# A change to a kernel

A Trainium2 kernel in raw Bass. Each change is traced through the code before it is run; then its result is given, and at the end why.

## The inputs

From the reference program:

~~~python
kernel_name = 'mk_xattn_ffn_d1_seqx_r8_d83af4'
~~~

The reference program's inputs, by name, type and shape:

~~~text
x: float32 [64, 64, 256]
ctx_2048: float32 [64, 64, 256]
mask_BxS2_ik0: int32 [64, 64]
L0_xattn_Wq: float32 [256, 256]
L0_xattn_bq: float32 [256]
L0_xattn_Wk: float32 [256, 256]
L0_xattn_bk: float32 [256]
L0_xattn_Wv: float32 [256, 256]
L0_xattn_bv: float32 [256]
L0_xattn_Wo: float32 [256, 256]
L0_xattn_bo: float32 [256]
L0_xattn_ln_gamma: float32 [256]
L0_xattn_ln_beta: float32 [256]
L0_xattn_residual_scale: float32 []
L0_ffn_norm_w: float32 [256]
L0_ffn_w_gv: float32 [2048, 256]
L0_ffn_w_out: float32 [256, 1024]
~~~

## The kernel

This version passes the check below. Parts that the changes do not touch are left out, as marked.

~~~python
from contextlib import ExitStack
import numpy as np
import concourse.bass as bass
from concourse import mybir
ALU = mybir.AluOpType
ACT = mybir.ActivationFunctionType
AX = mybir.AxisListType
F32 = mybir.dt.float32
BF16 = mybir.dt.bfloat16
F32R = mybir.dt.float32r
I32 = mybir.dt.int32
P = 128
BATCH, SEQ, D = 64, 64, 256
HEADS, HD = 16, 16
HIDDEN = 1024
TOKENS = BATCH * SEQ
GROUP = 512
GROUPS = TOKENS // GROUP
TILES = GROUP // P
KC = D // P
HC = HIDDEN // P
HPC = HEADS // KC
VS = HD + 1
EPS = 1e-5
QB = 127.0
SCORE_CLIP = 50.0
EXP_HIGH = float(np.exp(np.float64(SCORE_CLIP)))
EXP_LOW = float(np.exp(np.float64(-SCORE_CLIP)))
PROBS_EPS = 1e-8
ROUND = 1.5 * 2.0 ** 23
Z_TURN_AT = 5
SCORE_BANK = (0, 1, 2)
WEIGH_BANK = (1, 2, 0, 1)
X_BANK, AV_BANK, Q_BANK, O_BANK, K_BANK, V_BANK = (2, 0), (2, 0), (1, 1), (2, 0), (2, 0), (1, 2)
def nth(step, per_step, i):
    return step * per_step + i + 1
def build_program(nc, x, ctxT, maskT, wqT, wkT, wvT, woT, bqc, bkc, bvc, bo, gamma, beta, rscale,
                  norm_w, wgvT, woutT, ident, out):
    stack = ExitStack()
    with stack:
        def sb(name, shape, dtype=F32):
            return stack.enter_context(nc.sbuf_tensor(name, shape, dtype))
        def sem(name):
            return stack.enter_context(nc.semaphore(name))
        w_q, w_k, w_v, w_o = (sb(n, [P, KC, D]) for n in ("w_q", "w_k", "w_v", "w_o"))
        w_q2, w_k2, w_v2 = ([sb(f"{n}_{part}", [P, KC, D], F32R) for part in ("high", "low")] for n in ("w_q", "w_k", "w_v"))
        w_gv8 = sb("w_gv8", [P, KC, 2 * HIDDEN], BF16)
        w_out8 = sb("w_out8", [P, HC, D], BF16)
        wraw = sb("wraw", [P, KC, 2 * HIDDEN])
        wraw2 = sb("wraw2", [P, HC, D])
        eye = sb("eye", [P, P])
        eye16 = sb("eye16", [P, P], BF16)
        ones = sb("ones", [P, P])
        bq_c, bk_c, bv_c = (sb(n, [P, KC]) for n in ("bq_c", "bk_c", "bv_c"))
        bv_rep = sb("bv_rep", [P, KC, P])
        bo_b, gamma_b, beta_b, norm_b = (sb(n, [P, D]) for n in ("bo_b", "gamma_b", "beta_b", "norm_b"))
# ... lines 57 to 61 left out
        wsum = sb("wsum", [P, 2])
        wscale = sb("wscale", [P, 2])
# ... lines 64 to 72 left out
        xh = sb("xh", [P, TILES, D])
# ... lines 74 to 80 left out
        xhT = sb("xhT", [P, KC, GROUP])
        ctx_2 = [sb(f"ctx_{part}", [P, KC, GROUP], F32R) for part in ("high", "low")]
        xhT_2 = [sb(f"xhT_{part}", [P, KC, GROUP], F32R) for part in ("high", "low")]
        qT = sb("qT", [P, KC, GROUP])
# ... lines 85 to 124 left out
        hq = sb("hq", [P, 2])
        hd = sb("hd", [P, 2])
        ht = wraw[:, 1, :].rearrange("p (b n) -> p b n", b=2)
        h8 = sb("h8", [P, 2, HIDDEN], BF16)
        h8T = sb("h8T", [P, HC, P], BF16)
        y_t = wraw2[:, TILES:2 * TILES, :]
        bank = [stack.enter_context(nc.psum_tensor(f"bank{i}", [P, GROUP], F32)) for i in range(3)]
        gv_ps = stack.enter_context(nc.psum_tensor("gv_ps", [P, 2, 2, GROUP], F32))
        ffn_ps = stack.enter_context(nc.psum_tensor("ffn_ps", [P, GROUP], F32))
        ffn16 = ffn_ps[:, :].bitcast(BF16)
        loaded_proj, loaded_rest, loaded_wffn = sem("loaded_proj"), sem("loaded_rest"), sem("loaded_wffn")
        x_loaded, ctx_loaded, xb_loaded = sem("x_loaded"), sem("ctx_loaded"), sem("xb_loaded")
        chain = sem("chain")
        wsum_ready, wtot_ready, wround_ready, wtern_ready = (sem(n) for n in ("wsum_ready", "wtot_ready", "wround_ready", "wtern_ready"))
        bvrep_ready, wobv_ready = sem("bvrep_ready"), sem("wobv_ready")
        pool_set, qbd_zeroed, vbd_set, eye16_ready = sem("pool_set"), sem("qbd_zeroed"), sem("vbd_set"), sem("eye16_ready")
        stats1_done, mv1_done, ve1_done, rstd1_done = (sem(n) for n in ("stats1_done", "mv1_done", "ve1_done", "rstd1_done"))
        xb_ready, xh_ready, xT_ready, xT_copied = sem("xb_ready"), sem("xh_ready"), sem("xT_ready"), sem("xT_copied")
        w_split, ctx_high, ctx_split, x_high, x_split = (sem(n) for n in ("w_split", "ctx_high", "ctx_split", "x_high", "x_split"))
        w_high = sem("w_high")
        q_ready, q_copied = sem("q_ready"), sem("q_copied")
# ... lines 146 to 150 left out
        weighed, zr_ready, av_ready = sem("weighed"), sem("zr_ready"), sem("av_ready")
# ... lines 152 to 169 left out
        N_PROJ, N_REST = 6, 8
        block = stack.enter_context(nc.Block())
        def steps(eng, first_step, step):
            first_step()
            with eng.Fori(1, GROUPS - 2) as k:
                step(k, True, True, True, True)
            step(GROUPS - 2, True, True, True, False)
            step(GROUPS - 1, True, True, False, False)
            step(GROUPS, False, True, False, False)
        def starts(k):
            return isinstance(k, int) and k == 0
        def low_part(queue, whole, parts, c, done):
            queue.tensor_tensor(parts[1][:, c, :], whole[:, c, :], parts[0][:, c, :].bitcast(F32), ALU.subtract).then_inc(done, 1)
        @block.sync
        def _(sp):
            def load_x(k):
                sp.dma_start(x_t[:, :, :], x_v[k]).then_inc(x_loaded, 16)
            def load_xb(k):
                sp.dma_start(xb[:, :, :], x_v[k]).then_inc(xb_loaded, 16)
            def load_ctx(k):
                for c in range(KC):
                    sp.dma_start(ctx_t[:, c, :], ctx_v[:, c, k, :]).then_inc(ctx_loaded, 16)
            sp.sem_inc(stored, 16 * TILES)
            load_x(0)
            sp.dma_start(eye[:, :], ident).then_inc(loaded_proj, 16)
            sp.dma_start(w_q[:, :, :], wqT.rearrange("(c p) n -> p c n", p=P)).then_inc(loaded_proj, 16)
            sp.dma_start(bq_c[:, :], bqc).then_inc(loaded_proj, 16)
            sp.dma_start(bk_c[:, :], bkc).then_inc(loaded_proj, 16)
            sp.dma_start(w_k[:, :, :], wkT.rearrange("(c p) n -> p c n", p=P)).then_inc(loaded_proj, 16)
            load_ctx(0)
            sp.dma_start(w_v[:, :, :], wvT.rearrange("(c p) n -> p c n", p=P)).then_inc(loaded_proj, 16)
            sp.dma_start(wraw[:, :, :], wgvT.rearrange("(c p) n -> p c n", p=P)).then_inc(loaded_wffn, 16)
            sp.dma_start(wraw2[:, :, :], woutT.rearrange("(c p) n -> p c n", p=P)).then_inc(loaded_wffn, 16)
            sp.dma_start(mask_i[:, :], maskT).then_inc(loaded_rest, 16)
            sp.dma_start(w_o[:, :, :], woT.rearrange("(c p) n -> p c n", p=P)).then_inc(loaded_rest, 16)
# ... lines 205 to 211 left out
            def spread_q(k, c):
                sp.wait_ge(q_copied, nth(k, KC, c))
                if c == 0 and starts(k):
                    sp.wait_ge(qbd_zeroed, 1)
                elif c == 0:
                    sp.wait_ge(scores_ready, nth(k - 1, 8, 7))
                for h in range(HPC):
                    sp.dma_start(q_bd[HD * h:HD * h + HD, c, h, :],
                                 qT[HD * h:HD * h + HD, c, :]).then_inc(q_spread[c], 16)
            def store(k, t):
                sp.wait_ge(y_ready, nth(k, TILES, t))
                sp.dma_start(out_v[k - 1][:, t, :], y_t[:, t, :]).then_inc(stored, 16)
# ... lines 224 to 243 left out
        def _(pool):
            def stand():
                pool.sem_inc(stood_pool, 1)
# ... lines 247 to 255 left out
            def ahead_norm(k):
                pool.wait_ge(mv1_done, nth(k, TILES, TILES - 1))
                nc.gpsimd.tensor_tensor(ve1[:, :], mv1[:, :, 1], c_eps[:, :], ALU.add).then_inc(ve1_done, 1)
                pool.wait_ge(ve1_done, nth(k, 1, 0))
                nc.gpsimd.tensor_tensor(rstd1[:, :], ve1[:, :], c_roots[:, 0, :], ALU.pow).then_inc(rstd1_done, 1)
                pool.wait_ge(rstd1_done, nth(k, 2, 0))
                nc.gpsimd.tensor_tensor(m_rstd1[:, :], mv1[:, :, 0], rstd1[:, :], ALU.mult).then_inc(rstd1_done, 1)
                pool.wait_ge(rstd1_done, nth(k, 2, 1))
                nc.gpsimd.tensor_tensor(neg_m_rstd1[:, :], m_rstd1[:, :], c_neg[:, :], ALU.mult).then_inc(norm1_ready, 1)
            def feed_scales(k):
                tt = nc.gpsimd.tensor_tensor
                pool.wait_ge(zscale_done, nth(k, 2, 0))
                tt(cg[:, :], zd[:, :], cs[:, :], ALU.mult).then_inc(cg_ready, 1)
                pool.wait_ge(cg_ready, nth(k, 1, 0))
                tt(cg_inv[:, :], cg[:, :], c_neg[:, :], ALU.pow).then_inc(floor_done, 1)
                tt(cgo[:, :], cg[:, :], c_out[:, :], ALU.mult).then_inc(floor_done, 1)
                pool.wait_ge(floor_done, nth(k, 3, 1))
                tt(h_floor[:, :], cg_inv[:, :], c_eps[:, :], ALU.mult).then_inc(floor_done, 1)
            def down_scale(k, t):
                c = slice(t % 2, t % 2 + 1)
                pool.wait_ge(hscale_done, nth(k, 2 * TILES, 2 * t))
                nc.gpsimd.tensor_tensor(hd[:, c], hm[:, c], cgo[:, t:t + 1], ALU.mult).then_inc(hd_ready, 1)
            def tops(k):
                if not starts(k):
                    pool.wait_ge(probs_ready, nth(k - 1, 6, 5))
                    pool.wait_ge(last_probs_ready, nth(k - 1, 2, 1))
                stand()
                nc.gpsimd.tensor_copy(top[:, :], top_all[:, bass.ds(k * TILES, TILES)]).then_inc(top_ready, 1)
            def clip_last(k):
                pool.wait_ge(top_ready, nth(k, 1, 0))
                for c in range(KC):
                    pool.wait_ge(exp_done, nth(k, 8, 6 + c))
                    stand()
                    p = probs[:, c * HPC:(c + 1) * HPC, TILES - 1, :]
                    nc.gpsimd.tensor_scalar(p, p, top[:, TILES - 1:TILES], EXP_LOW, ALU.min, ALU.max).then_inc(last_probs_ready, 1)
            def split_ctx(k):
                pool.wait_ge(ctx_high, nth(k, KC, 1))
                for c in range(KC):
                    low_part(nc.gpsimd, ctx_t, ctx_2, c, ctx_split)
            def split_x(k):
                pool.wait_ge(x_high, nth(k, KC, 1))
                for c in range(KC):
                    low_part(nc.gpsimd, xhT, xhT_2, c, x_split)
            def residual(k):
                pool.wait_ge(xb_loaded, 16 * (k + 1))
                stand()
                for t in range(TILES):
                    ins = nc.gpsimd.tensor_tensor(xb[:, t, :], xb[:, t, :], beta_b[:, :], ALU.add)
                ins.then_inc(xb_ready, 1)
            def out_norm(k):
                pool.wait_ge(mv2_done, nth(k, TILES, TILES - 1))
                stand()
                nc.gpsimd.tensor_scalar(ve2[:, :], mv2[:, :, 1], rs2[:, 0:1], EPS, ALU.mult, ALU.add).then_inc(ve2_done, 1)
                pool.wait_ge(ve2_done, nth(k, 1, 0))
                nc.gpsimd.tensor_tensor(rstd2[:, :], ve2[:, :], c_roots[:, 0, :], ALU.pow).then_inc(rstd2_ready, 1)
            def feed_norm(k):
                tt = nc.gpsimd.tensor_tensor
                pool.wait_ge(mv3_done, nth(k - 1, TILES, TILES - 1))
                stand()
                nc.gpsimd.tensor_scalar(sq3[:, 0, :], mv3[:, :, 1], 1.0, EPS, ALU.mult, ALU.add).then_inc(sq3_done, 1)
                for i in (1, 2):
                    nc.gpsimd.tensor_scalar(sq3[:, i, :], mv3[:, :, 1], 1.0 + EPS, EPS * EPS, ALU.mult, ALU.add).then_inc(sq3_done, 1)
                pool.wait_ge(sq3_done, nth(k - 1, 3, 2))
                tt(root3[:, :, :], sq3[:, :, :], c_roots[:, :, :], ALU.pow).then_inc(root3_done, 1)
# ... lines 320 to 322 left out
                tt(z_floor[:, :], root3[:, 2, :], c_epsq[:, :], ALU.mult)
                tt(cs[:, :], root3[:, 1, :], c_gv[:, :], ALU.mult).then_inc(norm3_ready, 1)
                tt(one_r1[:, :], root3[:, 0, :], ones[:, 0:TILES], ALU.add).then_inc(res_scale_ready, 1)
                tt(m_r1[:, :], root3[:, 0, :], mv3[:, :, 0], ALU.mult).then_inc(res_scale_ready, 1)
                pool.wait_ge(res_scale_ready, nth(k - 1, 3, 1))
                tt(neg_m_r1[:, :], m_r1[:, :], c_neg[:, :], ALU.mult).then_inc(res_scale_ready, 1)
            ahead_norm(0)
            nc.gpsimd.memset(q_bd[:, :, :, :], 0.0).then_inc(qbd_zeroed, 1)
# ... lines 331 to 356 left out
                    residual(k)
                if feed:
                    down_scale(k, 2)
                    down_scale(k, 3)
                if attend:
                    out_norm(k)
            def first_step():
                pool.wait_ge(bounds_ready, 1)
                tops(0)
                split_ctx(1)
                split_x(1)
                residual(0)
                ahead_norm(2)
                out_norm(0)
            steps(pool, first_step, step)
        @block.tensor
        def _(pe):
            for done, n in ((z8T_ready, 1), (gv_ready, 16), (h8T_ready, TILES), (y_ps_ready, TILES)):
                pe.sem_inc(done, n)
            def output_bias():
                pe.wait_ge(bvrep_ready, 1)
                for c in range(KC):
                    mm = nc.tensor.matmul(ffn_ps[:, 0:D], bv_rep[:, c, :], w_o[:, c, :], start=c == 0, stop=c == KC - 1)
                mm.then_inc(wobv_ready, 1)
            def weight_sums():
                pe.wait_ge(wsum_ready, 2)
                nc.tensor.matmul(gv_ps[:, 0, 0, 0:2], ones[:, :], wsum[:, :], start=True, stop=True).then_inc(wtot_ready, 1)
            def x_turn(k, c):
                if not starts(k):
                    pe.wait_ge(exp_done, nth(k - 1, 8, 5 + c))
                for t in range(TILES):
                    if c == 0:
                        pe.wait_ge(xh_ready, nth(k, TILES, t))
                    mm = nc.tensor.transpose(bank[X_BANK[c]][:, t * P:(t + 1) * P], xh[:, t, c * P:(c + 1) * P], eye[:, :])
                mm.then_inc(xT_ready, 1)
            def three_passes(where, still, moving, split=None):
                passes = [(i, a, b) for a, b in ((0, 0), (1, 0), (0, 1)) for i in range(KC)]
                for n, (i, a, b) in enumerate(passes):
                    if split is not None and b == 1:
                        pe.wait_ge(split, i + 1)
                    mm = nc.tensor.matmul(where, still(a, i), moving(b, i), start=n == 0, stop=n == len(passes) - 1)
                return mm
            def project(c, w, src, where, done, split=None):
                three_passes(where[:, :], lambda a, i: w[a][:, i, c * P:(c + 1) * P], lambda b, i: src[b][:, i, :], split).then_inc(done, 1)
            def q_project(k, c):
                if c == 0 and not starts(k):
                    pe.wait_ge(x_split, nth(k, KC, 1))
                if not starts(k) and c == 0:
                    pe.wait_ge(av_ready, nth(k - 1, TILES, 3))
                elif c == 1:
                    pe.wait_ge(q_copied, nth(k, KC, 0))
                if starts(k) and c == 0:
                    pe.wait_ge(x_high, KC)
                project(c, w_q2, xhT_2, bank[Q_BANK[c]], q_ready, x_split if starts(k) and c == 0 else None)
            def k_project(k, c):
                if c == 0:
                    pe.wait_ge(ctx_split, nth(k, KC, 1))
                if not starts(k):
                    pe.wait_ge(d_ready, nth(k - 1, TILES, 2 * c + 1))
                project(c, w_k2, ctx_2, bank[K_BANK[c]], k_ready)
            def v_project(k, half):
                if half == 1:
                    pe.wait_ge(k_copied, nth(k, KC, 0))
                else:
                    pe.wait_ge(q_copied, nth(k, KC, 1))
                for j in range(2):
                    t = 2 * half + j
                    mm = three_passes(bank[V_BANK[half]][:, j * D:(j + 1) * D],
                                      lambda a, i: ctx_2[a][:, i, t * P:(t + 1) * P], lambda b, i: w_v2[b][:, i, :])
                mm.then_inc(v_ready, 1)
            def scores(k, u):
                t, c = divmod(u, KC)
                if u == 0:
                    pe.wait_ge(k_copied, nth(k, KC, 1))
                if u < KC:
                    pe.wait_ge(q_spread[c], 16 * HPC * (k + 1))
                if u in (1, 2):
                    pe.wait_ge(v_copied, nth(k, 2, u - 1))
                if u >= 3:
                    pe.wait_ge(exp_done, nth(k, 8, u - 3))
                for e in range(2):
                    s = 2 * t + e
                    mm = nc.tensor.matmul(bank[SCORE_BANK[u % 3]][e * SEQ:(e + 1) * SEQ, :], kT[:, c, s * SEQ:(s + 1) * SEQ],
                                          q_bd[:, c, :, s * SEQ:(s + 1) * SEQ], start=True, stop=True)
                mm.then_inc(scores_ready, 1)
            def weigh(k, t, ahead):
                if t < 3:
                    pe.wait_ge(probs_ready, nth(k, 6, 2 * t + 1))
                else:
                    pe.wait_ge(last_probs_ready, nth(k, 2, 1))
                if t == 0:
                    pe.wait_ge(exp_done, nth(k, 8, 7))
                elif t < 3 and ahead:
                    pe.wait_ge(xT_copied, nth(k + 1, KC, t - 1))
                elif t == 3:
                    pe.wait_ge(av_ready, nth(k, TILES, 0))
                if t == 0:
                    pe.wait_ge(v_copied, nth(k, 2, 1))
                where = bank[WEIGH_BANK[t]][:, 0:2 * HPC * VS].rearrange("p (e h j) -> p e h j", e=2, h=HPC)
                for h in range(HPC):
                    for c in range(KC):
                        for half in range(2):
                            row = c * SEQ + half * 32
                            mm = nc.tensor.matmul(where[row:row + 32, :, h, :],
                                                  probs[:, c * HPC + h, t, half * 32:half * 32 + 32],
                                                  v_bd[:, t, c * HPC + h, :], start=True, stop=True, tile_position=(0, row))
                mm.then_inc(weighed, 1)
            def av_turn(k, half):
                pe.wait_ge(av_ready, nth(k, TILES, 2 * half + 1))
                for j in range(2):
                    t = 2 * half + j
                    for e in range(2):
                        where = bank[AV_BANK[half]][:, j * D:(j + 1) * D].rearrange("p (c e s) -> p e c s", c=KC, e=2)
                        mm = nc.tensor.transpose(where[:, e], av[:, t, e * HPC:(e + 1) * HPC, :].rearrange("p h d -> p (h d)"), eye[:, :])
                mm.then_inc(avT_ready, 1)
            def o_project(k, half):
                pe.wait_ge(avT_copied, nth(k, 2, half))
                for j in range(2):
                    t = 2 * half + j
                    for c in range(KC):
                        mm = nc.tensor.matmul(bank[O_BANK[half]][:, j * D:(j + 1) * D], avT[:, t, c, :], w_o[:, c, :],
                                              start=c == 0, stop=c == KC - 1)
                mm.then_inc(o_ready, 1)
            def z_turn(k):
                if isinstance(k, int) and k == 1 or not isinstance(k, int):
                    pe.wait_ge(wtern_ready, 3)
                    pe.wait_ge(eye16_ready, 1)
                pe.wait_ge(y_ready, nth(k - 1, TILES, TILES - 1))
                for c in range(KC):
                    for t in range(TILES):
                        if c == 0:
                            pe.wait_ge(z8_ready, nth(k, TILES, t))
                        mm = nc.tensor.transpose(ffn16[:, c * GROUP + t * P:c * GROUP + (t + 1) * P],
                                                 z8[:, t, c * P:(c + 1) * P], eye16[:, :])
                mm.then_inc(z8T_ready, 1)
            def gate_value(k, t):
                for half in range(2):
                    if t == 0 and half == 0:
                        pe.wait_ge(z8T_copied, nth(k, 1, 0))
                    n = 2 * t + half - 2
                    pe.wait_ge(h_ready, nth(k, 8, n) if n >= 0 else nth(k - 1, 8, 8 + n))
                    for part in (1, 0):
                        at = part * HIDDEN + half * GROUP
                        for i in range(KC):
                            mm = nc.tensor.matmul(gv_ps[:, half, part, :], z8T[:, i, t * P:(t + 1) * P],
                                                  w_gv8[:, i, at:at + GROUP], start=i == 0, stop=i == KC - 1)
                        mm.then_inc(gv_ready, 1)
            def h_turn(k, t):
                pe.wait_ge(h8_ready, nth(k, TILES, t))
                if t > 0:
                    pe.wait_ge(y_ready, nth(k, TILES, t - 1))
                for i in range(HC):
                    mm = nc.tensor.transpose(ffn16[:, i * P:(i + 1) * P], h8[:, t % 2, i * P:(i + 1) * P], eye16[:, :])
                mm.then_inc(h8T_ready, 1)
            def down(k, t):
                pe.wait_ge(h8T_copied, nth(k, TILES, t))
                for i in range(HC):
                    mm = nc.tensor.matmul(ffn_ps[:, 0:D], h8T[:, i, :], w_out8[:, i, :], start=i == 0, stop=i == HC - 1)
                mm.then_inc(y_ps_ready, 1)
            def step(k, attend, feed, ahead, far):
                for u in range(8):
# ... lines 518 to 560 left out
                if feed:
                    h_turn(k, 3)
                if ahead:
                    v_project(k + 1, 0)
                if feed:
                    down(k, 3)
                if ahead:
                    v_project(k + 1, 1)
            pe.wait_ge(loaded_proj, 16 * N_PROJ)
            for c in range(2):
                x_turn(0, c)
            pe.wait_ge(w_split, 3 * KC)
            q_project(0, 0)
            k_project(0, 0)
            q_project(0, 1)
            k_project(0, 1)
            v_project(0, 0)
            v_project(0, 1)
            output_bias()
            def first_step():
                for u in range(8):
                    scores(0, u)
                    if u == 2:
                        weight_sums()
                x_turn(1, 0)
                x_turn(1, 1)
                for t in range(TILES):
                    weigh(0, t, True)
                for half in range(2):
                    av_turn(0, half)
                for half in range(2):
                    o_project(0, half)
                for todo in (k_project, q_project, v_project):
                    for c in range(2):
                        todo(1, c)
            steps(pe, first_step, step)
        @block.scalar
        def _(act):
            act.sem_inc(silu_ready, 8)
            act.sem_inc(ht_ready, TILES)
            act.sem_inc(z8T_copied, 1)
            act.sem_inc(h8T_copied, TILES)
            act.sem_inc(res_ready, TILES)
            def load_table(func):
                nc.scalar.activation(warm[:, :], ones[:, 0:1], func).then_inc(table_ready, 1)
            def x_norm(k, tiles):
                if tiles[0] == 0:
                    act.wait_ge(norm1_ready, nth(k, 1, 0))
                    if not starts(k):
                        act.wait_ge(xT_ready, nth(k - 1, KC, 1))
                for t in tiles:
                    nc.scalar.activation(xh[:, t, :], x_t[:, t, :], ACT.Identity, scale=rstd1[:, t:t + 1],
                                         bias=neg_m_rstd1[:, t:t + 1]).then_inc(xh_ready, 1)
            def x_evac(k, c):
                act.wait_ge(xT_ready, nth(k, KC, c))
                if c == 0 and not starts(k):
                    act.wait_ge(x_split, nth(k - 1, KC, 1))
                nc.scalar.activation(xhT[:, c, :], bank[X_BANK[c]][:, :], ACT.Copy).then_inc(xT_copied, 1)
            def x_highs(k):
                if not starts(k):
                    act.wait_ge(q_ready, nth(k - 1, KC, 1))
                for c in range(KC):
                    act.wait_ge(xT_copied, nth(k, KC, c))
                    nc.scalar.activation(xhT_2[0][:, c, :], xhT[:, c, :], ACT.Copy).then_inc(x_high, 1)
            def ctx_highs(k):
                act.wait_ge(ctx_loaded, 16 * KC * (k + 1))
                if not starts(k):
                    act.wait_ge(v_ready, nth(k - 1, 2, 1))
                for c in range(KC):
                    nc.scalar.activation(ctx_2[0][:, c, :], ctx_t[:, c, :], ACT.Copy).then_inc(ctx_high, 1)
            def q_evac(k, c):
                act.wait_ge(q_ready, nth(k, KC, c))
                if not starts(k):
                    act.wait_ge(q_spread[c], 16 * HPC * k)
                nc.scalar.activation(qT[:, c, :], bank[Q_BANK[c]][:, :], ACT.Identity, bias=bq_c[:, c:c + 1]).then_inc(q_copied, 1)
            def k_evac(k, c):
                act.wait_ge(k_ready, nth(k, KC, c))
                if c == 0 and not starts(k):
                    act.wait_ge(scores_ready, nth(k - 1, 8, 7))
                nc.scalar.activation(kT[:, c, :], bank[K_BANK[c]][:, :], ACT.Identity, bias=bk_c[:, c:c + 1]).then_inc(k_copied, 1)
            def v_evac(k, half):
                act.wait_ge(v_ready, nth(k, 2, half))
                if half == 0 and not starts(k):
                    act.wait_ge(weighed, nth(k - 1, TILES, 3))
                elif half == 0:
                    act.wait_ge(vbd_set, 3)
                for e in range(2):
                    ins = nc.scalar.activation(
                        v_bd[e * SEQ:(e + 1) * SEQ, 2 * half:2 * half + 2, :, e * VS:e * VS + HD],
                        bank[V_BANK[half]][e * SEQ:(e + 1) * SEQ, :].rearrange("p (j h d) -> p j h d", j=2, d=HD), ACT.Copy)
                ins.then_inc(v_copied, 1)
            def exps(k, u):
                t, c = divmod(u, KC)
                act.wait_ge(scores_ready, nth(k, 8, u))
                if c == 0 and not starts(k):
                    act.wait_ge(weighed, nth(k - 1, TILES, t))
                nc.scalar.activation(probs[:, c * HPC:(c + 1) * HPC, t, :],
                                     bank[SCORE_BANK[u % 3]][:, :].rearrange("p (h s) -> p h s", s=SEQ),
                                     ACT.Exp, scale=HD ** -0.5).then_inc(exp_done, 1)
            def z_evac(k):
                act.wait_ge(z8T_ready, nth(k, 1, 0))
                act.wait_ge(gv_ready, nth(k - 1, 16, 15))
                nc.scalar.activation(z8T[:, :, :].rearrange("p c n -> p (c n)"), ffn16, ACT.Copy).then_inc(z8T_copied, 1)
            def weight_ints(part):
                act.wait_ge(wround_ready, part + 1)
                raw, to = ((wraw2[:, :, :], w_out8[:, :, :]), (wraw[:, 0, :], w_gv8[:, 0, :]), (wraw[:, 1, :], w_gv8[:, 1, :]))[part]
                nc.scalar.activation(to, raw, ACT.Copy, bias=-ROUND).then_inc(wtern_ready, 1)
            def residual(k, t):
                if t == 0:
                    act.wait_ge(res_scale_ready, nth(k - 1, 3, 2))
                    act.wait_ge(y_ready, nth(k - 1, TILES, TILES - 1))
                nc.scalar.activation(res_t[:, t, :], x1[:, t, :], ACT.Identity, scale=one_r1[:, t:t + 1],
                                     bias=neg_m_r1[:, t:t + 1]).then_inc(res_ready, 1)
            def silu(k, t):
                for half in range(2):
                    n = 2 * t + half
                    act.wait_ge(gv_ready, nth(k, 16, 2 * n))
                    if n == 0:
                        act.wait_ge(cg_ready, nth(k, 1, 0))
                    act.wait_ge(h_ready, nth(k, 8, n - 2) if n >= 2 else nth(k - 1, 8, 6 + n))
                    nc.scalar.activation(sg[:, half, :], gv_ps[:, half, 1, :], ACT.Silu, scale=cg[:, t:t + 1]).then_inc(silu_ready, 1)
            def h_quant(k, t):
                act.wait_ge(hscale_done, nth(k, 2 * TILES, 2 * t + 1))
                act.wait_ge(h8_ready, nth(k, TILES, t - 2) if t >= 2 else nth(k - 1, TILES, 2 + t))
                nc.scalar.activation(ht[:, t % 2, :], h_t[:, t % 2, :, :].rearrange("p a b -> p (a b)"), ACT.Copy,
                                     bias=ROUND, scale=hq[:, t % 2:t % 2 + 1]).then_inc(ht_ready, 1)
            def h_evac(k, t):
                act.wait_ge(h8T_ready, nth(k, TILES, t))
                nc.scalar.activation(h8T[:, :, :].rearrange("p c n -> p (c n)"), ffn16, ACT.Copy).then_inc(h8T_copied, 1)
            def av_evac(k, half):
                act.wait_ge(avT_ready, nth(k, 2, half))
                if half == 0 and not starts(k):
                    act.wait_ge(o_ready, nth(k - 1, 2, 1))
                nc.scalar.activation(avT[:, 2 * half:2 * half + 2, :, :].rearrange("p t c n -> p (t c n)"),
                                     bank[AV_BANK[half]][:, :], ACT.Copy).then_inc(avT_copied, 1)
            def step(k, attend, feed, ahead, far):
                for u in range(8):
# ... lines 698 to 744 left out
                if feed:
                    h_evac(k, 3)
                if far:
                    x_norm(k + 2, (2, 3))
                if ahead:
                    v_evac(k + 1, 0)
                    v_evac(k + 1, 1)
            x_norm(0, range(TILES))
            for c in range(KC):
                x_evac(0, c)
            x_highs(0)
            ctx_highs(0)
            act.wait_ge(loaded_proj, 16 * N_PROJ)
            q_evac(0, 0)
            k_evac(0, 0)
            q_evac(0, 1)
            x_norm(1, range(TILES))
            k_evac(0, 1)
            v_evac(0, 0)
            v_evac(0, 1)
            def first_step():
                for u in range(8):
                    exps(0, u)
                    if u == 2:
                        ctx_highs(1)
                x_evac(1, 0)
                x_evac(1, 1)
                x_highs(1)
                av_evac(0, 0)
                av_evac(0, 1)
                weight_ints(0)
                k_evac(1, 0)
                k_evac(1, 1)
                weight_ints(1)
                q_evac(1, 0)
                q_evac(1, 1)
                x_norm(2, range(TILES))
                v_evac(1, 0)
                v_evac(1, 1)
                weight_ints(2)
            steps(act, first_step, step)
        @block.vector
        def _(dve):
            n_chain = 0
            def link(ins):
                nonlocal n_chain
                ins.then_inc(chain, 1)
                n_chain += 1
                dve.wait_ge(chain, n_chain)
            def stand():
                dve.sem_inc(stood_dve, 1)
            def aggregate(k, stat, mv, done, aggregated):
                dve.wait_ge(done, nth(k, TILES, TILES - 1))
                stand()
                for t in range(TILES):
                    nc.vector.bn_aggr(mv[:, t, :], stat[:, t, :]).then_inc(aggregated, 1)
            def ahead_stats(k):
                dve.wait_ge(x_loaded, 16 * (k + 1))
                for t in range(TILES):
                    nc.vector.bn_stats(stat1[:, t, :], x_t[:, t, :]).then_inc(stats1_done, 1)
                aggregate(k, stat1, mv1, stats1_done, mv1_done)
            def weight_magnitudes():
                dve.wait_ge(loaded_wffn, 32)
                for i, raw in enumerate((wraw, wraw2)):
                    nc.vector.tensor_reduce(wsum[:, i:i + 1], raw[:, :, :], AX.XY, ALU.add,
                                            apply_absolute_value=True).then_inc(wsum_ready, 1)
            def weight_scales():
                dve.wait_ge(wtot_ready, 1)
                for i, n in enumerate((2 * HIDDEN * D, HIDDEN * D)):
                    link(nc.vector.tensor_scalar(wscale[:, i:i + 1], gv_ps[:, 0, 0, i:i + 1], 1.0 / n, EPS, ALU.mult, ALU.max))
                link(nc.vector.reciprocal(winv[:, :], wscale[:, :]))
                for i, c in enumerate((c_gv, c_out)):
                    nc.vector.tensor_scalar(c[:, :], ones[:, 0:TILES], wscale[:, i:i + 1], None, ALU.mult).then_inc(means_ready, 1)
            def weight_quant(part):
                raw, i = ((wraw2[:, :, :], 1), (wraw[:, 0, :], 0), (wraw[:, 1, :], 0))[part]
                link(nc.vector.tensor_scalar(raw, raw, winv[:, i:i + 1], 1.0, ALU.mult, ALU.min))
                nc.vector.tensor_scalar(raw, raw, -1.0, ROUND, ALU.max, ALU.add).then_inc(wround_ready, 1)
            def clip(k, units):
                dve.wait_ge(top_ready, nth(k, 1, 0))
                for u in units:
                    t, c = divmod(u, KC)
                    dve.wait_ge(exp_done, nth(k, 8, u))
                    p = probs[:, c * HPC:(c + 1) * HPC, t, :]
                    nc.vector.tensor_scalar(p, p, top[:, t:t + 1], EXP_LOW, ALU.min, ALU.max).then_inc(
                        probs_ready if u < 6 else last_probs_ready, 1)
            def normalise(k, t):
                w = bank[WEIGH_BANK[t]][:, 0:HPC * 2 * VS].rearrange("p (g j) -> p g j", j=VS)
                dve.wait_ge(weighed, nth(k, TILES, t))
                nc.vector.reciprocal(zr[:, t, :], w[:, :, HD]).then_inc(zr_ready, 1)
                dve.wait_ge(zr_ready, nth(k, TILES, t))
                if t == 0 and not starts(k):
                    dve.wait_ge(avT_ready, nth(k - 1, 2, 1))
                nc.vector.scalar_tensor_tensor(
                    out=av[:, t, :, :], in0=w[:, :, 0:HD], scalar=1.0 / (1.0 + PROBS_EPS),
                    in1=zr[:, t, :].unsqueeze(2).broadcast_to([P, 2 * HPC, HD]),
                    op0=ALU.mult, op1=ALU.mult).then_inc(av_ready, 1)
            def attend_out(k):
                for t in range(TILES):
                    dve.wait_ge(o_ready, nth(k, 2, t // 2))
                    nc.vector.tensor_tensor(d_t[:, t, :], bank[O_BANK[t // 2]][:, (t % 2) * D:(t % 2 + 1) * D],
                                            bo_b[:, :], ALU.add).then_inc(d_ready, 1)
            def attend_stats(k):
                for t in range(TILES):
                    dve.wait_ge(d_ready, nth(k, TILES, t))
                    nc.vector.bn_stats(stat2[:, t, :], d_t[:, t, :]).then_inc(stats2_done, 1)
            def attend_centre(k):
                aggregate(k, stat2, mv2, stats2_done, mv2_done)
                dve.wait_ge(mv2_done, nth(k, TILES, TILES - 1))
                for t in range(TILES):
                    nc.vector.scalar_tensor_tensor(out=dg[:, t, :], in0=d_t[:, t, :], scalar=mv2[:, t, 0:1],
                                                   in1=gamma_b[:, :], op0=ALU.subtract, op1=ALU.mult).then_inc(dg_ready, 1)
            def attend_residual(k):
                dve.wait_ge(rstd2_ready, nth(k, 1, 0))
                dve.wait_ge(xb_ready, nth(k, 1, 0))
                dve.wait_ge(res_ready, nth(k, TILES, TILES - 1))
                for t in range(TILES):
                    dve.wait_ge(dg_ready, nth(k, TILES, t))
                    nc.vector.scalar_tensor_tensor(out=x1[:, t, :], in0=dg[:, t, :], scalar=rstd2[:, t:t + 1],
                                                   in1=xb[:, t, :], op0=ALU.mult, op1=ALU.add).then_inc(x1_ready, 1)
                for t in range(TILES):
                    dve.wait_ge(x1_ready, nth(k, TILES, t))
                    nc.vector.bn_stats(stat3[:, t, :], x1[:, t, :]).then_inc(stats3_done, 1)
                aggregate(k, stat3, mv3, stats3_done, mv3_done)
            def feed_scale(k):
                dve.wait_ge(mv3_done, nth(k, TILES, TILES - 1))
                for t in range(TILES):
                    nc.vector.scalar_tensor_tensor(out=z_t[:, t, :], in0=x1[:, t, :], scalar=mv3[:, t, 0:1],
                                                   in1=norm_b[:, :], op0=ALU.subtract, op1=ALU.mult).then_inc(z_ready, 1)
                for t in range(TILES):
                    dve.wait_ge(z_ready, nth(k, TILES, t))
                    ins = nc.vector.tensor_reduce(zmax[:, t:t + 1], z_t[:, t, :], AX.X, ALU.max, apply_absolute_value=True)
                ins.then_inc(zmax_ready, 1)
            def feed_quant(k):
# ... lines 878 to 881 left out
                nc.vector.scalar_tensor_tensor(out=zd[:, :], in0=zmax[:, :], scalar=1.0 / QB, in1=z_floor[:, :],
                                               op0=ALU.mult, op1=ALU.max).then_inc(zscale_done, 1)
                dve.wait_ge(zscale_done, nth(k, 2, 0))
                nc.vector.reciprocal(zq[:, :], zd[:, :]).then_inc(zscale_done, 1)
                dve.wait_ge(zscale_done, nth(k, 2, 1))
                for t in range(TILES):
                    nc.vector.tensor_scalar(zt[:, t, :], z_t[:, t, :], zq[:, t:t + 1], ROUND, ALU.mult, ALU.add).then_inc(zt_ready, 1)
                dve.wait_ge(z8T_ready, nth(k - 1, 1, 0))
                for t in range(TILES):
                    dve.wait_ge(zt_ready, nth(k, TILES, t))
                    nc.vector.tensor_scalar(z8[:, t, :], zt[:, t, :], ROUND, None, ALU.subtract).then_inc(z8_ready, 1)
            def hidden(k, t):
                b = t % 2
# ... lines 895 to 910 left out
            def h_round(k, t):
                dve.wait_ge(ht_ready, nth(k, TILES, t))
                dve.wait_ge(h8T_ready, nth(k, TILES, t - 2) if t >= 2 else nth(k - 1, TILES, 2 + t))
                nc.vector.tensor_scalar(h8[:, t % 2, :], ht[:, t % 2, :], ROUND, None, ALU.subtract).then_inc(h8_ready, 1)
            def feed_out(k, t):
                dve.wait_ge(y_ps_ready, nth(k, TILES, t))
                dve.wait_ge(hd_ready, nth(k, TILES, t))
                dve.wait_ge(res_ready, nth(k, TILES, t))
                if t == 0:
                    dve.wait_ge(stored, 16 * TILES * k)
                nc.vector.scalar_tensor_tensor(out=y_t[:, t, :], in0=ffn_ps[:, 0:D], scalar=hd[:, t % 2:t % 2 + 1],
                                               in1=res_t[:, t, :], op0=ALU.mult, op1=ALU.add).then_inc(y_ready, 1)
            def step(k, attend, feed, ahead, far):
                if feed:
# ... lines 925 to 972 left out
            for c in range(KC):
                dve.wait_ge(x_high, c + 1)
                low_part(nc.vector, xhT, xhT_2, c, x_split)
            for c in range(KC):
# ... lines 977 to 981 left out
            link(nc.vector.tensor_scalar(rs[:, :], rs[:, :], 0.0, 0.3, ALU.max, ALU.min))
            nc.vector.tensor_scalar(rs2[:, :], rs[:, :], rs[:, 0:1], None, ALU.mult).then_inc(chain, 1)
            nc.vector.tensor_scalar(gamma_b[:, :], gamma_b[:, :], rs[:, 0:1], None, ALU.mult).then_inc(chain, 1)
            nc.vector.tensor_scalar(mask_f[:, :], mask_i[:, :], 0.5, None, ALU.is_gt).then_inc(chain, 1)
            n_chain += 3
            dve.wait_ge(chain, n_chain)
            nc.vector.tensor_scalar(top_all[:, :], mask_f[:, :], EXP_HIGH - EXP_LOW, EXP_LOW, ALU.mult, ALU.add).then_inc(bounds_ready, 1)
            for c in range(KC):
                ins = nc.vector.tensor_scalar(bv_rep[:, c, :], ones[:, :], bv_c[:, c:c + 1], None, ALU.mult)
            ins.then_inc(bvrep_ready, 1)
            nc.vector.tensor_copy(eye16[:, :], eye[:, :]).then_inc(eye16_ready, 1)
            weight_magnitudes()
            def first_step():
                clip(0, range(3))
                weight_scales()
                weight_quant(0)
                clip(0, range(3, 8))
                for t in range(TILES):
                    normalise(0, t)
                ahead_stats(2)
                weight_quant(1)
                dve.wait_ge(wobv_ready, 1)
                link(nc.vector.tensor_tensor(bo_b[:, :], ffn_ps[:, 0:D], bo_b[:, :], ALU.add))
                attend_out(0)
                attend_stats(0)
                attend_centre(0)
                weight_quant(2)
                attend_residual(0)
                feed_scale(0)
            steps(dve, first_step, step)
def kernel(x, ctx_2048, mask_BxS2_ik0, L0_xattn_Wq, L0_xattn_bq, L0_xattn_Wk, L0_xattn_bk, L0_xattn_Wv,
           L0_xattn_bv, L0_xattn_Wo, L0_xattn_bo, L0_xattn_ln_gamma, L0_xattn_ln_beta,
# ... lines 1014 to 1016 left out
    def arr(a):
        return np.ascontiguousarray(np.asarray(a))
    def chunks(v):
        return arr(np.asarray(v).reshape(KC, P).T)
# ... lines 1021 to 1034 left out
    args = [nc.dram_tensor(n, a.shape, mybir.dt.from_np(a.dtype), kind="ExternalInput").ap() for n, a in arrays.items()]
    out = nc.dram_tensor("y_out", (TOKENS, D), F32, kind="ExternalOutput").ap()
# ... lines 1037 to 1040 left out
~~~

## The check

Each version is built for the chip and then run in the instruction-level simulator with its race detector on. The run must end, and the outputs must be finite and agree with the reference within bounds. A version can fail by a data race, a semaphore race, a deadlock, NaN or inf, wrong values, a read of memory that it has not written, or a refusal by the build. The simulator fills memory that was never written with NaN and refuses most reads of bytes that still belong to an earlier tile. The race detector takes semaphore waits and drains, with what follows from them, as order. Queue order serves between TensorE's matmuls and transposes, except in the row-tile case below; on another engine it does not order a compute instruction's write after an earlier compute instruction's read, whatever the distance. It also counts as data races, when nothing orders them, two engines on one PSUM bank and 32-partition quadrant, reads included; two matmuls from different row tiles of one tiling mode into one bank and quadrant; and two Pool instructions in which different Q7 cores both read or both write the same 16 partitions, the cores being counted from each operand's start partition. A wait on an engine's compute instruction covers its earlier compute instructions. Most reads of SBUF or PSUM bytes last written under another tensor's name are refused, padding included.

## Change 1, to the kernel above

~~~diff
--- before.py
+++ after.py
@@ -131,6 +131,8 @@
         bank = [stack.enter_context(nc.psum_tensor(f"bank{i}", [P, GROUP], F32)) for i in range(3)]
         gv_ps = stack.enter_context(nc.psum_tensor("gv_ps", [P, 2, 2, GROUP], F32))
         ffn_ps = stack.enter_context(nc.psum_tensor("ffn_ps", [P, GROUP], F32))
+        x_early = [[gv_ps[:, i, c, :] for c in range(KC)] for i in (0, 1)]
+        q_early = [[gv_ps[:, i, c, :] for c in range(KC)] for i in (1, 0)]
         ffn16 = ffn_ps[:, :].bitcast(BF16)
         loaded_proj, loaded_rest, loaded_wffn = sem("loaded_proj"), sem("loaded_rest"), sem("loaded_wffn")
         x_loaded, ctx_loaded, xb_loaded = sem("x_loaded"), sem("ctx_loaded"), sem("xb_loaded")
@@ -363,8 +365,8 @@
             def first_step():
                 pool.wait_ge(bounds_ready, 1)
                 tops(0)
+                split_x(1)
                 split_ctx(1)
-                split_x(1)
                 residual(0)
                 ahead_norm(2)
                 out_norm(0)
@@ -380,14 +382,15 @@
                 mm.then_inc(wobv_ready, 1)
             def weight_sums():
                 pe.wait_ge(wsum_ready, 2)
-                nc.tensor.matmul(gv_ps[:, 0, 0, 0:2], ones[:, :], wsum[:, :], start=True, stop=True).then_inc(wtot_ready, 1)
-            def x_turn(k, c):
-                if not starts(k):
+                nc.tensor.matmul(ffn_ps[:, D:D + 2], ones[:, :], wsum[:, :], start=True, stop=True).then_inc(wtot_ready, 1)
+            def x_turn(k, c, where=None):
+                if where is None:
+                    where = bank[X_BANK[c]]
                     pe.wait_ge(exp_done, nth(k - 1, 8, 5 + c))
                 for t in range(TILES):
                     if c == 0:
                         pe.wait_ge(xh_ready, nth(k, TILES, t))
-                    mm = nc.tensor.transpose(bank[X_BANK[c]][:, t * P:(t + 1) * P], xh[:, t, c * P:(c + 1) * P], eye[:, :])
+                    mm = nc.tensor.transpose(where[:, t * P:(t + 1) * P], xh[:, t, c * P:(c + 1) * P], eye[:, :])
                 mm.then_inc(xT_ready, 1)
             def three_passes(where, still, moving, split=None):
                 passes = [(i, a, b) for a, b in ((0, 0), (1, 0), (0, 1)) for i in range(KC)]
@@ -398,16 +401,18 @@
                 return mm
             def project(c, w, src, where, done, split=None):
                 three_passes(where[:, :], lambda a, i: w[a][:, i, c * P:(c + 1) * P], lambda b, i: src[b][:, i, :], split).then_inc(done, 1)
-            def q_project(k, c):
-                if c == 0 and not starts(k):
+            def q_project(k, c, where=None):
+                if starts(k):
+                    pe.wait_ge(x_high, KC)
+                else:
                     pe.wait_ge(x_split, nth(k, KC, 1))
-                if not starts(k) and c == 0:
-                    pe.wait_ge(av_ready, nth(k - 1, TILES, 3))
-                elif c == 1:
-                    pe.wait_ge(q_copied, nth(k, KC, 0))
-                if starts(k) and c == 0:
-                    pe.wait_ge(x_high, KC)
-                project(c, w_q2, xhT_2, bank[Q_BANK[c]], q_ready, x_split if starts(k) and c == 0 else None)
+                if where is None:
+                    where = bank[Q_BANK[c]]
+                    if c == 0:
+                        pe.wait_ge(av_ready, nth(k - 1, TILES, 3))
+                    else:
+                        pe.wait_ge(q_copied, nth(k, KC, 0))
+                project(c, w_q2, xhT_2, where, q_ready, x_split if starts(k) else None)
             def k_project(k, c):
                 if c == 0:
                     pe.wait_ge(ctx_split, nth(k, KC, 1))
@@ -419,6 +424,8 @@
                     pe.wait_ge(k_copied, nth(k, KC, 0))
                 else:
                     pe.wait_ge(q_copied, nth(k, KC, 1))
+                    if not starts(k):
+                        pe.wait_ge(av_ready, nth(k - 1, TILES, 3))
                 for j in range(2):
                     t = 2 * half + j
                     mm = three_passes(bank[V_BANK[half]][:, j * D:(j + 1) * D],
@@ -567,30 +574,32 @@
                 if ahead:
                     v_project(k + 1, 1)
             pe.wait_ge(loaded_proj, 16 * N_PROJ)
-            for c in range(2):
-                x_turn(0, c)
+            for c in range(KC):
+                x_turn(0, c, x_early[0][c])
             pe.wait_ge(w_split, 3 * KC)
-            q_project(0, 0)
+            q_project(0, 0, q_early[0][0])
+            q_project(0, 1, q_early[0][1])
             k_project(0, 0)
-            q_project(0, 1)
             k_project(0, 1)
             v_project(0, 0)
             v_project(0, 1)
-            output_bias()
+            for c in range(KC):
+                x_turn(1, c, x_early[1][c])
             def first_step():
                 for u in range(8):
                     scores(0, u)
                     if u == 2:
                         weight_sums()
-                x_turn(1, 0)
-                x_turn(1, 1)
-                for t in range(TILES):
-                    weigh(0, t, True)
+                        output_bias()
+                for c in range(KC):
+                    q_project(1, c, q_early[1][c])
+                for t in range(TILES):
+                    weigh(0, t, False)
                 for half in range(2):
                     av_turn(0, half)
                 for half in range(2):
                     o_project(0, half)
-                for todo in (k_project, q_project, v_project):
+                for todo in (k_project, v_project):
                     for c in range(2):
                         todo(1, c)
             steps(pe, first_step, step)
@@ -611,11 +620,11 @@
                 for t in tiles:
                     nc.scalar.activation(xh[:, t, :], x_t[:, t, :], ACT.Identity, scale=rstd1[:, t:t + 1],
                                          bias=neg_m_rstd1[:, t:t + 1]).then_inc(xh_ready, 1)
-            def x_evac(k, c):
+            def x_evac(k, c, where=None):
                 act.wait_ge(xT_ready, nth(k, KC, c))
                 if c == 0 and not starts(k):
                     act.wait_ge(x_split, nth(k - 1, KC, 1))
-                nc.scalar.activation(xhT[:, c, :], bank[X_BANK[c]][:, :], ACT.Copy).then_inc(xT_copied, 1)
+                nc.scalar.activation(xhT[:, c, :], (bank[X_BANK[c]] if where is None else where)[:, :], ACT.Copy).then_inc(xT_copied, 1)
             def x_highs(k):
                 if not starts(k):
                     act.wait_ge(q_ready, nth(k - 1, KC, 1))
@@ -628,11 +637,11 @@
                     act.wait_ge(v_ready, nth(k - 1, 2, 1))
                 for c in range(KC):
                     nc.scalar.activation(ctx_2[0][:, c, :], ctx_t[:, c, :], ACT.Copy).then_inc(ctx_high, 1)
-            def q_evac(k, c):
+            def q_evac(k, c, where=None):
                 act.wait_ge(q_ready, nth(k, KC, c))
                 if not starts(k):
                     act.wait_ge(q_spread[c], 16 * HPC * k)
-                nc.scalar.activation(qT[:, c, :], bank[Q_BANK[c]][:, :], ACT.Identity, bias=bq_c[:, c:c + 1]).then_inc(q_copied, 1)
+                nc.scalar.activation(qT[:, c, :], (bank[Q_BANK[c]] if where is None else where)[:, :], ACT.Identity, bias=bq_c[:, c:c + 1]).then_inc(q_copied, 1)
             def k_evac(k, c):
                 act.wait_ge(k_ready, nth(k, KC, c))
                 if c == 0 and not starts(k):
@@ -661,6 +670,9 @@
                 act.wait_ge(z8T_ready, nth(k, 1, 0))
                 act.wait_ge(gv_ready, nth(k - 1, 16, 15))
                 nc.scalar.activation(z8T[:, :, :].rearrange("p c n -> p (c n)"), ffn16, ACT.Copy).then_inc(z8T_copied, 1)
+            def weight_magnitudes():
+                act.wait_ge(loaded_wffn, 32)
+                nc.scalar.activation(w_gv8[:, :, :], wraw[:, :, :], ACT.Abs, accum_out=wsum[:, 0:1]).then_inc(wsum_ready, 1)
             def weight_ints(part):
                 act.wait_ge(wround_ready, part + 1)
                 raw, to = ((wraw2[:, :, :], w_out8[:, :, :]), (wraw[:, 0, :], w_gv8[:, 0, :]), (wraw[:, 1, :], w_gv8[:, 1, :]))[part]
@@ -751,36 +763,38 @@
                     v_evac(k + 1, 1)
             x_norm(0, range(TILES))
             for c in range(KC):
-                x_evac(0, c)
+                x_evac(0, c, x_early[0][c])
             x_highs(0)
             ctx_highs(0)
             act.wait_ge(loaded_proj, 16 * N_PROJ)
-            q_evac(0, 0)
+            for c in range(KC):
+                q_evac(0, c, q_early[0][c])
             k_evac(0, 0)
-            q_evac(0, 1)
-            x_norm(1, range(TILES))
             k_evac(0, 1)
+            weight_magnitudes()
             v_evac(0, 0)
             v_evac(0, 1)
+            x_norm(1, range(TILES))
             def first_step():
                 for u in range(8):
                     exps(0, u)
-                    if u == 2:
+                    if u in (0, 1):
+                        x_evac(1, u, x_early[1][u])
+                    if u == 1:
+                        x_highs(1)
+                    if u == 3:
                         ctx_highs(1)
-                x_evac(1, 0)
-                x_evac(1, 1)
-                x_highs(1)
+                for c in range(KC):
+                    q_evac(1, c, q_early[1][c])
+                weight_ints(0)
                 av_evac(0, 0)
                 av_evac(0, 1)
-                weight_ints(0)
+                weight_ints(1)
                 k_evac(1, 0)
                 k_evac(1, 1)
-                weight_ints(1)
-                q_evac(1, 0)
-                q_evac(1, 1)
-                x_norm(2, range(TILES))
                 v_evac(1, 0)
                 v_evac(1, 1)
+                x_norm(2, range(TILES))
                 weight_ints(2)
             steps(act, first_step, step)
         @block.vector
@@ -805,13 +819,12 @@
                 aggregate(k, stat1, mv1, stats1_done, mv1_done)
             def weight_magnitudes():
                 dve.wait_ge(loaded_wffn, 32)
-                for i, raw in enumerate((wraw, wraw2)):
-                    nc.vector.tensor_reduce(wsum[:, i:i + 1], raw[:, :, :], AX.XY, ALU.add,
-                                            apply_absolute_value=True).then_inc(wsum_ready, 1)
+                nc.vector.tensor_reduce(wsum[:, 1:2], wraw2[:, :, :], AX.XY, ALU.add,
+                                        apply_absolute_value=True).then_inc(wsum_ready, 1)
             def weight_scales():
                 dve.wait_ge(wtot_ready, 1)
                 for i, n in enumerate((2 * HIDDEN * D, HIDDEN * D)):
-                    link(nc.vector.tensor_scalar(wscale[:, i:i + 1], gv_ps[:, 0, 0, i:i + 1], 1.0 / n, EPS, ALU.mult, ALU.max))
+                    link(nc.vector.tensor_scalar(wscale[:, i:i + 1], ffn_ps[:, D + i:D + i + 1], 1.0 / n, EPS, ALU.mult, ALU.max))
                 link(nc.vector.reciprocal(winv[:, :], wscale[:, :]))
                 for i, c in enumerate((c_gv, c_out)):
                     nc.vector.tensor_scalar(c[:, :], ones[:, 0:TILES], wscale[:, i:i + 1], None, ALU.mult).then_inc(means_ready, 1)
@@ -993,6 +1006,8 @@
             weight_magnitudes()
             def first_step():
                 clip(0, range(3))
+                dve.wait_ge(wobv_ready, 1)
+                link(nc.vector.tensor_tensor(bo_b[:, :], ffn_ps[:, 0:D], bo_b[:, :], ALU.add))
                 weight_scales()
                 weight_quant(0)
                 clip(0, range(3, 8))
@@ -1000,8 +1015,6 @@
                     normalise(0, t)
                 ahead_stats(2)
                 weight_quant(1)
-                dve.wait_ge(wobv_ready, 1)
-                link(nc.vector.tensor_tensor(bo_b[:, :], ffn_ps[:, 0:D], bo_b[:, :], ALU.add))
                 attend_out(0)
                 attend_stats(0)
                 attend_centre(0)
~~~

### Trace

1. Hunks in order.
- Allocation: views `x_early[0][c]=gv_ps[:,0,c,:]`, `x_early[1][c]=gv_ps[:,1,c,:]`, `q_early[0][c]=gv_ps[:,1,c,:]`, `q_early[1][c]=gv_ps[:,0,c,:]`. Each is 512 fp32, one bank; name them G00, G01, G10, G11.
- Pool `first_step`: `split_x(1)` before `split_ctx(1)`.
- PE `weight_sums` writes `ffn_ps[:,256:258]`; `x_turn` takes `where`, waits on `exp_done` only without it.
- `q_project`: waits regrouped, `where` added.
- `v_project` half 0: new `av_ready` wait.
- PE order: group 0 and 1 x and q in G banks; `output_bias` moves behind `weight_sums`; `weigh(0,t,False)`.
- `x_evac`, `q_evac` take `where`.
- New ScalarE `weight_magnitudes`: Abs of `wraw` into `w_gv8`, `accum_out=wsum[:,0:1]`.
- ScalarE order changed.
- VectorE: reduces only `wraw2`; `weight_scales` reads `ffn_ps[:,256+i]`; the `bo_b` add moves before it.

2. G banks, group 0. `x_turn(0,c)` writes G00, G01; `x_evac(0,c)` waits `xT_ready>=c+1`. `q_project(0,c)` writes G10, G11 after `x_high>=2`; `q_evac(0,c)` waits `q_ready>=c+1`. All four are different banks, each read behind its writer's increment.

3. G banks, group 1. Does `x_turn(1,c)` overwrite G10/G11 while `q_evac(0,c)` reads them? `v_project(0,0)` precedes it on TensorE with `pe.wait_ge(q_copied, nth(0,2,1))` = 2, which closes it. `q_project(1,c)` writes G00/G01 after `x_split>=4`; `x_evac(0)` ended before `x_high>=2`. `q_evac(1,c)` waits `q_ready>=3,4`. The first `gate_value` reuse comes after `v_project(1,0)`'s `q_copied>=4`, and `k_copied` waits that cover `x_evac(1)`. Ordered.

4. `bank[0..2]` at the start. `k_project(0,c)` writes banks 2, 0; `v_project(0,0)` bank 1, now unused before; `v_project(0,1)` bank 2 after `k_copied>=1`. `scores(0,0)` bank 0 after `k_copied>=2`, u=1,2 after `v_copied>=1,2`. Closed.

5. `weigh(0,t,False)` uses banks 1,2,0,1 and loses the `xT_copied` waits. t=0 waits `exp_done>=8`, covering every score read; t=3 waits `av_ready>=1`. Group 1's x no longer sits in banks 2 and 0, so nothing else reads them. `av_turn(0,0)` into bank 2 waits `av_ready>=2`, covering `normalise(0,1)`; half 1 into bank 0 waits `>=4`. `v_project(1,0)` into bank 1 waits `av_ready>=nth(0,4,3)`=4, after `normalise(0,3)` read it. In the loop that wait repeats the one in `q_project(k,0)`.

6. The `ffn_ps` bank. TensorE writes columns 256:258, then 0:256 (`start=True` clears bits only; the Trainium skill, "PSUM — Partial Sum Buffer", states that data outside the written columns stays readable). Could VectorE read while `output_bias` writes the same bank? Its first access is behind `dve.wait_ge(wobv_ready, 1)`, incremented on the last `output_bias` matmul; `weight_scales` follows it. The next TensorE write, `z_turn(1)`, waits `wtern_ready>=3`, downstream of `weight_quant` and `weight_scales`. No collision. `w_o` is loaded on `loaded_rest`; TensorE reaches it through `bvrep_ready`, whose VectorE wait lies in left-out lines, and `output_bias` now only runs later than before.

7. ScalarE `weight_magnitudes`. Shapes match, [128,2,2048] both sides, 4096 elements; the Trainium skill, "ScalarE: Activation LUTs", lists abs in every table set and an accumulator output that adds fp32 results along the free dimension. Operands are SBUF; `wsum` column 0 is fp32, so the bf16 output does not touch the sum. `wsum_ready>=2` now comes from one ScalarE and one VectorE increment, both needed: unambiguous. The two writers hit different columns. VectorE's in-place `weight_quant(1)` on `wraw` follows `wtot_ready`, which follows `wsum_ready>=2`: the read is done. `weight_ints(1)` rewrites `w_gv8` after `wround_ready>=2`, reached through the same chain. Whether the accumulator starts at zero the Trainium skill does not say; no other printed ScalarE instruction uses it. `loaded_wffn>=32` needs only two unconditional DMAs.

8. SBUF write-after-read on ScalarE. `x_norm(1)` overwrites `xh` after `xT_ready>=2`. `x_evac(1,0)` overwrites `xhT[:,0]` after `x_split>=2`, whose `low_part` waited `x_high`, covering `x_highs(0)`'s read; `x_evac(1,1)` sits behind the same wait. `x_highs(1)` overwrites `xhT_2[0]` after `q_ready>=2`. Pool `split_x(1)` overwrites `xhT_2[1]` after `x_high>=4`, downstream of that. `ctx_highs(1)` waits `v_ready>=2`. `q_evac(1,c)` overwrites `qT[:,c]` after `q_spread[c]>=128`. `k_evac(1,0)` waits `scores_ready>=8`; `v_evac(1,0)` waits `weighed>=4`. `x_norm(2)` waits `xT_ready>=4`. `x_split` increments 1,2 (VectorE) precede 3,4 (Pool) via `x_evac(1,0)`'s wait.

9. Cycle at `x_turn(1)`. TensorE now needs `xh_ready>=5..8` before `scores(0,0)`. ScalarE issues `x_norm(1)` after `v_evac(0,1)`, which needs `v_ready>=2`, already issued. `x_norm(1)` needs `norm1_ready>=2`. It formerly stood before `k_evac(0,1)`, which `scores(0,0)` needed, so its suppliers cannot depend on scores. No cycle.

10. Cycle in `first_step`. `x_evac(1,u)` needs `xT_ready>=3,4`, given before the scores. After `scores(0,2)` TensorE waits `wsum_ready>=2` and `bvrep_ready`, both from prologues. VectorE: `clip(0,range(3))` needs `top_ready>=1` and `exp_done>=3`, then `wobv_ready`; available. `q_project(1)` needs `x_split>=4`: Pool runs `tops(0)`, then `split_x(1)` at `x_high>=4`, given after `exps(0,1)`. `q_evac(1,c)` needs `q_ready>=3,4`, issued before `weigh`. `weight_ints(0)` needs `weight_quant(0)`, ahead of `clip(0,range(3,8))`. `weight_ints(1)` needs `weight_quant(1)`, after `normalise` and `ahead_stats(2)` with `x_loaded>=48`; it now precedes `k_evac(1,0)`.

11. The SP sequence (lines 224 to 243) is left out and decides when `load_x(2)`, `load_ctx(1)` and `spread_q(1,c)` issue; it is not guessed. What the printed lines show: `ctx_highs(1)` moves from u=2 to u=3, still before `q_evac(1)`, so `load_ctx(1)` cannot have stood behind `spread_q(1,0)`, which waits `scores_ready>=8`. Formerly `ahead_stats(2)` preceded `attend_out(0)`, whose `d_ready` gates `k_project(1)`, which preceded `q_project(1)`; so `load_x(2)` stood before `spread_q(1)` and depended on nothing from `k_evac(1)`. Its source condition, `x_norm(1)`, is in the prologue. `spread_q(1,0)` keeps its `scores_ready>=8` wait before overwriting `q_bd`.

12. Pool order. `residual(0)`, `ahead_norm(2)` (`mv1_done>=12`), `out_norm(0)` keep their places. `x_norm(2)` now ends ScalarE's step and needs `norm1_ready>=3`, from `ahead_norm(2)`, which depends on no later ScalarE work. `x_t` holds group 2 until then; a later `x_norm(2)` only delays whatever waits on `xh_ready`.

13. Loop trips. For `k` from `Fori`, `where` is None and `starts(k)` false: `x_turn` keeps `exp_done`, `q_project` keeps `av_ready`/`q_copied` and repeats `x_split` at c=1. Counts per group of `xT_ready`, `q_ready`, `q_copied`, `x_split` remain 2: group 2 gives 5,6, group 7 gives 15,16.

14. Weighing. No race, cycle or unwritten read follows from the printed lines. The riskiest new accesses are `x_turn(1)` into G10/G11, closed by `pe.wait_ge(q_copied, nth(k, KC, 1))`, and the shared `ffn_ps` bank, closed by `dve.wait_ge(wobv_ready, 1)`. Residual doubt lies in the `accum_out` form and the unseen SP order. The version is expected to pass.

Verdict before the run: it passes the check (chance of passing: 77 in 100).

### Result

The version passed the check.

## Why change 1 passed

A near version failed with a data race:

~~~text
PsumBankConflict: PSUM bank conflict (core 0): DVE READ(ffn_ps) and the earlier PE WRITE(ffn_ps) both use PSUM bank 7, partitions 0-31, and nothing orders them: the earlier instruction is PE instruction #75 and engine DVE is only synchronized with PE instructions through #71.
Prior Instruction I-731 :  PE Matmult out=[dt.float32@ffn_ps_set:[[512, 128], [1, 256]]] in=[dt.float32@w_o_set+256:[[512, 128], [1, 256]], dt.float32@bv_rep_set+128:[[256, 128], [1, 128]]] start_tensor_calc=False stop_tensor_calc=True tile_size=(128, 128) tile_position=(0, 0)  update:S[wobv_ready]++1
[cut]
~~~

From that version to this one:

~~~diff
--- before.py
+++ after.py
@@ -591,5 +591,4 @@
                     if u == 2:
                         weight_sums()
-                    if u == 3:
                         output_bias()
                 for c in range(KC):
@@ -1008,4 +1007,6 @@
             def first_step():
                 clip(0, range(3))
+                dve.wait_ge(wobv_ready, 1)
+                link(nc.vector.tensor_tensor(bo_b[:, :], ffn_ps[:, 0:D], bo_b[:, :], ALU.add))
                 weight_scales()
                 weight_quant(0)
@@ -1015,6 +1016,4 @@
                 ahead_stats(2)
                 weight_quant(1)
-                dve.wait_ge(wobv_ready, 1)
-                link(nc.vector.tensor_tensor(bo_b[:, :], ffn_ps[:, 0:D], bo_b[:, :], ALU.add))
                 attend_out(0)
                 attend_stats(0)
~~~

The change moves the weight sums into `ffn_ps[:, D:D + 2]`, so they share one PSUM bank with the `output_bias` result in `ffn_ps[:, 0:D]`. TensorE writes that bank twice, `weight_sums` and then `output_bias`, and VectorE reads it in `weight_scales`. The deciding rule stands in the check and in the Trainium skill, "PSUM — Partial Sum Buffer": two engines on one bank and quadrant collide even at disjoint columns.

`wtot_ready` orders VectorE only behind the first write. The line that holds the version is `dve.wait_ge(wobv_ready, 1)`, now placed ahead of `weight_scales()`; `wobv_ready` rides on the last `output_bias` matmul.

In the near version that wait still stood after `weight_quant(1)`. The message names the prior instruction: I-731, the matmul of `bv_rep` and `w_o` into `ffn_ps` with `update:S[wobv_ready]++1`, PE #75, in bank 7, while VectorE was synchronized only through #71. The read is cut from the message; the only printed VectorE read of `ffn_ps` ahead of that wait is the `weight_scales` read of `ffn_ps[:, D + i:D + i + 1]`. Moving `output_bias` next to `weight_sums` would not order that read by itself (not run). In the original kernel the sums went to `gv_ps[:, 0, 0, 0:2]`, a different bank, and the only early read of `ffn_ps` was behind `wobv_ready`.

The trace in hindsight. Step 6 decided it: it asked whether VectorE could read `ffn_ps` while `output_bias` writes, and closed it with the line whose late placement failed the near version. Two steps are false in a detail that did not affect the verdict. Step 12 says `x_norm(2)` now ends ScalarE's step, but `weight_ints(2)` follows it. Step 7 credits the fp32 sum along the free dimension to the wrong page: the page it names says only that an accumulator output exists, and the sum is described on the page about activation tables.

Steps 6 (`w_o` through `bvrep_ready`), 9 (`norm1_ready` suppliers) and 11 (SP order) rested on left-out lines and argued from the earlier order. The pass settles for the simulator that `accum_out=wsum[:, 0:1]` builds and gives a usable sum, and that the unseen SP order forms no cycle; the accumulator's starting value on the chip is not run.

To carry over. When a small matmul result is moved into spare columns of a PSUM bank that another matmul also writes, check that each reader on another engine is ordered behind the last TensorE write into that bank and quadrant that can overlap it, not only behind its own producer.
